# A change to a kernel

A Trainium2 kernel in raw Bass. Each change is traced through the code before it is run; then its result is given, and at the end why.

## The inputs

From the reference program:

~~~python
kernel_name = 'mk_flamingo_gated_d2_seqx_r4_308b7f'
~~~

The reference program's inputs, by name, type and shape:

~~~text
x: float32 [4, 512, 512]
ctx_1024: float32 [4, 512, 256]
fside_BxSx2_0: float32 [4, 512, 2]
g_xattn: float32 [2]
g_ffn: float32 [2]
L0_xattn_in_proj_w: float32 [512, 256]
L0_xattn_conv_w: float32 [512, 1, 4]
L0_xattn_conv_b: float32 [512]
L0_xattn_x_proj_w: float32 [48, 512]
L0_xattn_dt_proj_w: float32 [512, 16]
L0_xattn_dt_proj_b: float32 [512]
L0_xattn_A_log: float32 [512, 16]
L0_xattn_D: float32 [512]
L0_ffn_gate_w: float32 [512, 16]
L0_ffn_expert_bias: float32 [16]
L0_ffn_shared_gate_w: float32 [512, 256]
L0_ffn_shared_up_w: float32 [512, 256]
L0_ffn_shared_down_w: float32 [256, 512]
L0_ffn_experts_gate_up: float32 [16, 512, 512]
L0_ffn_experts_down: float32 [16, 256, 512]
L1_xattn_Wq: float32 [512, 512]
L1_xattn_Wkv: float32 [256, 1024]
L1_xattn_Wout: float32 [512, 512]
L1_xattn_bout: float32 [512]
L1_ffn_w1: float32 [2048, 512]
L1_ffn_w2: float32 [512, 2048]
~~~

## The kernel

This version passes the check below. Parts that the changes do not touch are left out, as marked.

~~~python
from contextlib import ExitStack
import numpy as np
import concourse.bass as bass
from concourse import mybir
F32 = mybir.dt.float32
BF16 = mybir.dt.bfloat16
I32 = mybir.dt.int32
U32 = mybir.dt.uint32
U8 = mybir.dt.uint8
ALU = mybir.AluOpType
ACT = mybir.ActivationFunctionType
AX = mybir.AxisListType
P = 128
B, L, D = 4, 512, 512
DC = 256
T = B * L
NT = T // P
TB = L // P
KD = D // P
KC = DC // P
E4 = D // P
NS = 16
R = 16
EPS = 1e-5
LN_VAR = 2 * NT + 1
LN_RSTD = 2 * NT + 2
LN_READY = 2 * NT + 3
def mamba(nc, x_sb, ident, tg, a, bc_dram):
    JOBS = 2 * E4
    STEPS = NS // 4
    with ExitStack() as ctx:
        def sb(name, shape, dt=F32):
            return ctx.enter_context(nc.sbuf_tensor("m_" + name, shape, dt))
        def sem(name):
            return ctx.enter_context(nc.semaphore("m_" + name))
# ... lines 36 to 45 left out
        stats = sb("stats", [P, NT, 6])
        mv = sb("mv", [P, NT, 2])
        rstd = sb("rstd", [P, NT])
        nmr = sb("nmr", [P, NT])
# ... lines 50 to 65 left out
        py = [ctx.enter_context(nc.psum_tensor(f"m_y{i}", [P, L], F32)) for i in range(E4)]
# ... lines 67 to 75 left out
        s_ln = sem("ln_steps")
        s_sd = sem("ln_std")
# ... lines 78 to 92 left out
        s_q = sem("series_steps")
# ... lines 94 to 153 left out
        def _(pool):
            pool.memset(xpad[:, :, 0:3], 0.0).then_inc(s_pad, 1)
            pool.memset(dA[:], 0.0).then_inc(s_dz, 1)
            def prep_b(b):
# ... lines 158 to 163 left out
                pool.tensor_tensor(dt[:, p], dt[:, p], ll[:], ALU.add).then_inc(s_dt, 1)
# ... lines 165 to 192 left out
        def _(act):
            act.wait_ge(s_wld, 16 * 8)
            act.activation(negA[:], negA[:], ACT.Exp).then_inc(s_negA0, 1)
            act.wait_ge(s_ln, LN_VAR)
            act.activation(rstd[:], rstd[:], ACT.Sqrt).then_inc(s_sd, 1)
            act.wait_ge(s_pad, 1)
            def prep_a(b):
                p = b % 2
                if b == 0:
                    act.wait_ge(s_ln, LN_READY)
                for et in range(E4):
# ... lines 204 to 206 left out
                    act.activation(xpad[:, et, 3:3 + L], pp[et % 2][:], ACT.Copy).then_inc(s_xc, 1)
                if b >= 2:
                    act.wait_ge(s_g, E4 * (b - 1))
                for t in range(TB):
                    n = b * TB + t
                    act.activation(gate[:, p, t], x_sb[:, n], ACT.Silu, scale=rstd[:, n:n + 1],
                                   bias=nmr[:, n:n + 1]).then_inc(s_gate, 1)
                if b >= 2:
                    act.wait_ge(s_y0, E4 * (b - 1))
                for et in range(E4):
                    act.wait_ge(s_cv, 4 * (E4 * b + et + 1))
                    act.activation(u[:, p, et], conv[:, et], ACT.Silu, bias=conv_b[:, et:et + 1]).then_inc(s_u, 1)
# ... lines 219 to 222 left out
                act.activation(xdbl[:, p, :], px[0:R + 2 * NS, :], ACT.Copy).then_inc(s_xdc, 1)
            def prep_b(b):
                for et in range(E4):
                    act.wait_ge(s_dtp, E4 * b + et + 1)
                    if b >= 1 and et == 0:
                        act.wait_ge(s_m, b)
                        act.wait_ge(s_q, 4 * b)
                    act.activation(ee[:, et], pp[et % 2][:], ACT.Abs, bias=dt_b[:, et:et + 1]).then_inc(s_abs, 1)
                act.wait_ge(s_abs, E4 * (b + 1))
                act.activation(ee[:], ee[:], ACT.Exp, scale=-1.0).then_inc(s_e, 1)
# ... lines 233 to 235 left out
                act.activation(ll[:], ee[:], ACT.Ln, bias=1.0).then_inc(s_l, 1)
            def step(b, i):
                for k in range(2):
                    for et in range(E4):
# ... lines 240 to 242 left out
                        for m in range(2):
                            last = act.activation(dA[:, et % 2, m, 1:L], dt[:, b % 2, et, 1:L], ACT.Exp,
                                                  scale=negA[:, bass.ds(i * 4 + (et * NS + k * 2 + m), 1)])
# ... lines 246 to 250 left out
            for b in range(B):
# ... lines 252 to 259 left out
                if b + 1 < B:
# ... lines 261 to 263 left out
                if b + 1 < B:
                    prep_b(b + 1)
        @block.vector
        def _(dve):
            for t in range(NT):
                dve.bn_stats(stats[:, t], x_sb[:, t]).then_inc(s_ln, 1)
            dve.wait_ge(s_ln, NT)
            for t in range(NT):
                dve.bn_aggr(mv[:, t], stats[:, t]).then_inc(s_ln, 1)
            dve.wait_ge(s_ln, 2 * NT)
            dve.tensor_scalar(rstd[:], mv[:, :, 1], EPS, None, ALU.add).then_inc(s_ln, 1)
            dve.wait_ge(s_sd, 1)
            dve.reciprocal(rstd[:], rstd[:]).then_inc(s_ln, 1)
            dve.wait_ge(s_ln, LN_RSTD)
            dve.scalar_tensor_tensor(nmr[:], mv[:, :, 0], -1.0, rstd[:], ALU.mult, ALU.mult).then_inc(s_ln, 1)
# ... lines 279 to 282 left out
            def prep_a(b):
                for et in range(E4):
# ... lines 285 to 287 left out
                    for k in range(4):
# ... lines 289 to 291 left out
                        else:
                            dve.wait_ge(s_cv, 4 * (E4 * b + et) + k)
                            dve.scalar_tensor_tensor(conv[:, et], xpad[:, et, k:k + L], conv_w[:, et, k:k + 1],
                                                     conv[:, et], ALU.mult, ALU.add).then_inc(s_cv, 1)
            def prep_b(b):
                p = b % 2
                for et in range(E4):
                    dve.wait_ge(s_abs, E4 * b + et + 1)
                    dve.tensor_scalar(dt[:, p, et], pp[et % 2][:], dt_b[:, et:et + 1], 0.0, ALU.add, ALU.max)\
# ... lines 301 to 303 left out
                dve.tensor_scalar(conv[:], ee[:], -0.25, None, ALU.mult).then_inc(s_q, 1)
                for k, c in enumerate((1.0 / 3, -0.5, 1.0)):
                    dve.wait_ge(s_q, 4 * b + k + 1)
                    dve.scalar_tensor_tensor(conv[:], conv[:], c, ee[:], ALU.add, ALU.mult).then_inc(s_q, 1)
                dve.wait_ge(s_q, 4 * b + 4)
# ... lines 309 to 311 left out
            def scan(b, i, k, et):
# ... lines 313 to 317 left out
                dve.tensor_tensor_scan(hs[:, et % 2].rearrange("p s l -> p (s l)"),
                                       dA[:, et % 2].rearrange("p s l -> p (s l)"),
                                       dBu[:, et % 2].rearrange("p s l -> p (s l)"), 0.0, ALU.mult, ALU.add)\
# ... lines 321 to 334 left out
            def finish(b):
                for et in range(E4):
                    dve.wait_ge(s_y, (b + 1) * STEPS * JOBS - E4 + et + 1)
                    dve.wait_ge(s_gate, TB * (b + 1))
# ... lines 339 to 341 left out
                    if et >= 1:
                        add(b, et - 1)
                add(b, E4 - 1)
            def add(b, et):
                dve.wait_ge(s_t, E4 * b + et + 1)
                xv = x_sb[:, b * TB:(b + 1) * TB, et * P:(et + 1) * P]
                dve.scalar_tensor_tensor(xv, pt[:], tg[:, 0:1], xv, ALU.mult, ALU.add).then_inc(s_add, 1)
            prep_a(0)
            prep_b(0)
            for b in range(B):
# ... lines 352 to 358 left out
                if b + 1 < B:
# ... lines 360 to 363 left out
                if b + 1 < B:
                    prep_b(b + 1)
        @block.tensor
        def _(pe):
# ... lines 368 to 412 left out
            for b in range(B):
# ... lines 414 to 420 left out
                if b + 1 < B:
# ... lines 422 to 424 left out
                for et in range(E4):
# ... lines 426 to 428 left out
                    for t in range(TB):
                        last = pe.transpose(pt[:, t, :], ty[:, et % 2, t * P:(t + 1) * P], ident[:])
                    last.then_inc(s_t, 1)
                if b + 1 < B:
                    prep_b(b + 1)
NE = 16
# ... lines 435 to 438 left out
def moe(nc, x_sb, ident, tg, a, xg_dram, yg_dram, s_zero):
    with ExitStack() as ctx:
        def sb(name, shape, dt=F32):
            return ctx.enter_context(nc.sbuf_tensor("e_" + name, shape, dt))
        def sem(name):
            return ctx.enter_context(nc.semaphore("e_" + name))
        xn = sb("xn", [P, NT, D])
        xnT = sb("xnT", [P, KD, T])
        stats = sb("stats", [P, NT, 6])
        mv = sb("mv", [P, NT, 2])
        rstd = sb("rstd", [P, NT])
        nmr = sb("nmr", [P, NT])
        w_gate = sb("w_gate", [P, KD, NE])
        bias = sb("bias", [P, NE])
# ... lines 453 to 455 left out
        ws1 = sb("ws1", [P, KD, 2 * F])
        ws2 = sb("ws2", [P, KF, D])
        w1 = sb("w1", [P, RING, KD, 2 * F])
        w2 = sb("w2", [P, RING, KF, D])
        xg = sb("xg", [P, 2, D])
        xgT = sb("xgT", [P, 2, KD, P])
# ... lines 462 to 464 left out
        yo = sb("yo", [P, 2, D])
# ... lines 466 to 487 left out
        yk = xn[:, 0:4].rearrange("p (t k) d -> p t k d", k=2)
        pxt = [ctx.enter_context(nc.psum_tensor(f"e_xt{i}", [P, KD, P], F32)) for i in range(2)]
        pgu = [ctx.enter_context(nc.psum_tensor(f"e_gu{i}", [P, 2 * F], F32)) for i in range(2)]
        pht = ctx.enter_context(nc.psum_tensor("e_ht", [P, 4, P], F32))
        pyo = [ctx.enter_context(nc.psum_tensor(f"e_y{i}", [P, D], F32)) for i in range(2)]
        prt = ctx.enter_context(nc.psum_tensor("e_rt", [P, 2, NT, NE], F32))
        s_w = sem("weights_loaded")
        s_ln = sem("ln_steps")
        s_sd = sem("ln_std")
        s_xn = sem("normalised")
        s_xt = sem("x_transposed")
        s_xtc = sem("x_transposed_copied")
# ... lines 500 to 522 left out
        def _(sp):
            sp.dma_start(w_gate[:], a["gate_w"].rearrange("(k p) e -> p k e", p=P)).then_inc(s_w, 16)
            sp.dma_start(bias[:], a["ex_bias"].partition_broadcast(P)).then_inc(s_w, 16)
# ... lines 526 to 552 left out
        def _(pool):
            pool.wait_ge(s_slot, 1)
            pool.wait_ge(s_zero, 16)
            for k in range(2):
                for t in range(NT):
                    pool.indirect_dma_start(xg_dram.rearrange("j p d -> (j p) d"),
                                            bass.IndirectOffsetOnAxis(ap=slot[:, k, t:t + 1], axis=0),
                                            xn[:, t, :], None).then_inc(s_sct, 16)
# ... lines 561 to 581 left out
        def _(act):
            act.wait_ge(s_ln, LN_VAR)
            act.activation(rstd[:], rstd[:], ACT.Sqrt).then_inc(s_sd, 1)
            act.wait_ge(s_ln, LN_READY)
            for t in range(NT):
                act.activation(xn[:, t], x_sb[:, t], ACT.Identity, scale=rstd[:, t:t + 1], bias=nmr[:, t:t + 1])\
                    .then_inc(s_xn, 1)
# ... lines 589 to 597 left out
            def tile(j, par, more=True):
                act.wait_ge(s_xt, NT + 1 + j)
                act.wait_ge(s_gu, NT + j - 1)
                act.activation(xgT[:, par], pxt[par][:], ACT.Copy).then_inc(s_xtc, 1)
# ... lines 602 to 621 left out
        def _(dve):
            for t in range(NT):
                dve.bn_stats(stats[:, t], x_sb[:, t]).then_inc(s_ln, 1)
            dve.wait_ge(s_ln, NT)
            for t in range(NT):
                dve.bn_aggr(mv[:, t], stats[:, t]).then_inc(s_ln, 1)
            dve.wait_ge(s_ln, 2 * NT)
            dve.tensor_scalar(rstd[:], mv[:, :, 1], EPS, None, ALU.add).then_inc(s_ln, 1)
            dve.wait_ge(s_sd, 1)
            dve.reciprocal(rstd[:], rstd[:]).then_inc(s_ln, 1)
            dve.wait_ge(s_ln, LN_RSTD)
            dve.scalar_tensor_tensor(nmr[:], mv[:, :, 0], -1.0, rstd[:], ALU.mult, ALU.mult).then_inc(s_ln, 1)
# ... lines 634 to 636 left out
            for t in range(NT):
                dve.wait_ge(s_xt, t + 1)
                dve.tensor_copy(xnT[:, :, t * P:(t + 1) * P], pxt[t % 2][:]).then_inc(s_xtc, 1)
# ... lines 640 to 645 left out
            done(dve.tensor_tensor(biased[:], score[:], bias[:].unsqueeze(1).broadcast_to([P, NT, NE]), ALU.add))
# ... lines 647 to 657 left out
            done(dve.tensor_tensor(member[:], onehot[:, 0], onehot[:, 1], ALU.add))
# ... lines 659 to 661 left out
            for t in range(NT):
                done(dve.tensor_tensor(cum[:, t + 1], cum[:, t], tot[:, t], ALU.add))
            done(dve.tensor_scalar(cnti[:, 0], cum[:, NT], float(P - 1), None, ALU.add))
# ... lines 665 to 667 left out
            done(dve.tensor_tensor_scan(cnt[:, 1], cnt[:, 3], cnt[:, 0], 0.0, ALU.mult, ALU.add))
            done(dve.tensor_tensor(cnt[:, 2], cnt[:, 1], cnt[:, 0], ALU.subtract))
# ... lines 670 to 672 left out
            done(dve.tensor_reduce(ejf[:], over[:], AX.X, ALU.add))
            dve.tensor_scalar(ej[:], ejf[:], float(NE - 1), None, ALU.min).then_inc(s_ej, 1)
            dve.tensor_scalar(ends[:], cnt[:, 1], float(NT), None, ALU.add).then_inc(s_ej, 1)
            done(dve.tensor_tensor(pos[:], prt[:, 0], cum[:, 0:NT], ALU.add))
            done(dve.tensor_tensor(pos[:], pos[:], cnt[:, 2].unsqueeze(1).broadcast_to([P, NT, NE]), ALU.add))
# ... lines 678 to 681 left out
            for k in range(2):
                dve.tensor_reduce(slotf[:, k], prod[:, k], AX.X, ALU.add)
                last = dve.tensor_reduce(sk[:, k], prod[:, 2 + k], AX.X, ALU.add)
            done(last)
            dve.tensor_copy(slot[:], slotf[:]).then_inc(s_slot, 1)
            done(dve.tensor_tensor(den[:], sk[:, 0], sk[:, 1], ALU.add))
            done(dve.tensor_scalar(den[:], den[:], 1e-20, None, ALU.add))
            done(dve.reciprocal(den[:], den[:]))
            for k in range(2):
                last = dve.scalar_tensor_tensor(wk[:, k], sk[:, k], tg[:, 0:1], den[:], ALU.mult, ALU.mult)
# ... lines 692 to 697 left out
            def hidden_copy(n, par):
# ... lines 699 to 701 left out
                dve.tensor_copy(hT[:, par], pht[:, 2 * par:2 * par + 2]).then_inc(s_htc, 1)
            def shared_out(t):
                dve.wait_ge(s_y, t + 1)
                dve.scalar_tensor_tensor(x_sb[:, t], pyo[t % 2][:], tg[:, 0:1], x_sb[:, t], ALU.mult, ALU.add)\
# ... lines 706 to 731 left out
            for t in range(NT):
                dve.wait_ge(s_gat[t % 2], 32 * (t // 2 + 1))
                for k in range(2):
                    if k == 1:
                        dve.wait_ge(s_cmb, 2 * t + 1)
                    dve.scalar_tensor_tensor(x_sb[:, t], yk[:, t % 2, k], wk[:, k, t:t + 1], x_sb[:, t],
                                             ALU.mult, ALU.add).then_inc(s_cmb, 1)
        def logits_tile(pe, t):
            pe.wait_ge(s_xtc, t + 1)
            for k in range(KD):
                last = pe.matmul(prt[:, 0, t], xnT[:, k, t * P:(t + 1) * P], w_gate[:, k], start=(k == 0),
                                 stop=(k == KD - 1))
            return last
        @block.tensor
        def _(pe):
            pe.wait_ge(s_w, 16 * 7)
            for t in range(NT):
                pe.wait_ge(s_xn, t + 1)
                if t >= 2:
                    pe.wait_ge(s_xtc, t - 1)
                for k in range(KD):
                    last = pe.transpose(pxt[t % 2][:, k], xn[:, t, k * P:(k + 1) * P], ident[:])
                last.then_inc(s_xt, 1)
# ... lines 755 to 757 left out
            def up(n, lhs, rhs, par):
                if not (isinstance(n, int) and n < 2):
                    pe.wait_ge(s_hm, n - 1)
                for k in range(KD):
                    last = pe.matmul(pgu[par][:], lhs(k), rhs(k), start=(k == 0), stop=(k == KD - 1))
                last.then_inc(s_gu, 1)
            def turn(n, par):
# ... lines 765 to 767 left out
                for k in range(KF):
                    last = pe.transpose(pht[:, 2 * par + k], hm[:, par, k * P:(k + 1) * P], ident[:])
# ... lines 770 to 794 left out
            def fetch(j, par, nload):
                pe.wait_ge(s_ld[par], nload)
                if not (isinstance(j, int) and j < 2):
                    pe.wait_ge(s_xtc, NT + j - 1)
                for k in range(KD):
                    last = pe.transpose(pxt[par][:, k], xg[:, par, k * P:(k + 1) * P], ident[:])
                last.then_inc(s_xt, 1)
            def routed_up(j, par, e):
                pe.wait_ge(s_wr, e + 1)
                pe.wait_ge(s_xtc, NT + j + 1)
# ... lines 805 to 833 left out
NG = B * NH // G4
# ... lines 835 to 839 left out
MAGIC = 12582912.0
VW = HD + 1
def attention_inputs(nc, x_sb, ident, a, qk_dram, v_dram):
    ITEMS = 2 * KD
    N = B * ITEMS
    with ExitStack() as ctx:
        def sb(name, shape, dt=F32):
            return ctx.enter_context(nc.sbuf_tensor("q_" + name, shape, dt))
        def sem(name):
            return ctx.enter_context(nc.semaphore("q_" + name))
        stats = sb("stats", [P, NT, 6])
        mv = sb("mv", [P, NT, 2])
        rstd = sb("rstd", [P, NT])
        nmr = sb("nmr", [P, NT])
        xn = sb("xn", [P, 2, D])
        xnT = sb("xnT", [P, KD, T])
        ctxT = sb("ctxT", [P, KC, T])
        wq = sb("wq", [P, KD, D])
        wkv = sb("wkv", [P, KC, 2 * D])
# ... lines 859 to 871 left out
        pxt = [ctx.enter_context(nc.psum_tensor(f"q_xt{i}", [P, KD, P], F32)) for i in range(2)]
# ... lines 873 to 876 left out
        s_ln = sem("ln_steps")
        s_sd = sem("ln_std")
        s_xn = sem("normalised")
        s_xt = sem("x_transposed")
        s_xtc = sem("x_transposed_copied")
# ... lines 882 to 905 left out
        def _(sp):
# ... lines 907 to 913 left out
            for t in range(NT):
                sp.wait_ge(s_vc, t + 1)
                sp.dma_start(v_dram[(t // TB) * 8:(t // TB + 1) * 8, :, t % TB, :].rearrange("g p c -> p g c"),
# ... lines 917 to 922 left out
            with sp.Fori(0, B) as i:
# ... lines 924 to 929 left out
        def run(eng, steps, lag):
            for m in range(ITEMS):
                steps(0, m)
            with eng.Fori(1, B) as i:
                for m in range(ITEMS):
                    steps(i, m)
            for m in range(lag):
                steps(B, m)
        def at(i, m, k):
            if m >= k:
                return (i, m - k) if not isinstance(i, int) or i < B else None
# ... lines 941 to 944 left out
        def _(pool):
            pool.memset(va[:, :, :, HD:VW], 1.0).then_inc(s_one, 1)
            def steps(i, m):
                if it := at(i, m, 1):
# ... lines 949 to 952 left out
                    pool.tensor_tensor(qr[:, r], t1[:, r], t2[:, r], ALU.add).then_inc(s_qr, 1)
# ... lines 954 to 956 left out
                    pool.tensor_tensor(r1[:, r], qr[:, r], parts[:, r, 0], ALU.subtract).then_inc(s_r1, 1)
                if it := at(i, m, 2):
                    n, r = it[0] * ITEMS + it[1], it[1] % 4
                    pool.wait_ge(s_p2, n + 1)
                    pool.tensor_tensor(parts[:, r, 2], r1[:, r], parts[:, r, 1], ALU.subtract).then_inc(s_p3, 1)
            run(pool, steps, 2)
        @block.scalar
        def _(act):
            act.wait_ge(s_ln, LN_VAR)
            act.activation(rstd[:], rstd[:], ACT.Sqrt).then_inc(s_sd, 1)
            act.wait_ge(s_one, 1)
            for t in range(NT):
# ... lines 969 to 971 left out
                act.activation(va[:, t % 2, :, 0:HD], pv[t % 2][:], ACT.Copy).then_inc(s_vc, 1)
            act.wait_ge(s_ln, LN_READY)
            for t in range(NT):
                if t >= 2:
                    act.wait_ge(s_xt, t - 1)
                act.activation(xn[:, t % 2], x_sb[:, t], ACT.Identity, scale=rstd[:, t:t + 1], bias=nmr[:, t:t + 1])\
                    .then_inc(s_xn, 1)
            act.wait_ge(s_a, 5)
            act.activation(ang[:], ang[:], ACT.Sin).then_inc(s_sin, 1)
            def steps(i, m):
                if at(i, m, 0):
# ... lines 983 to 987 left out
                    act.activation(qs[:, m % 4], pq[m % 2][:], ACT.Copy, scale=SCALE if m % 2 == 0 else 1.0)\
                        .then_inc(s_qc, 1)
                if it := at(i, m, 1):
# ... lines 991 to 994 left out
                    act.activation(parts[:, r, 0], qr[:, r], ACT.Copy).then_inc(s_p1, 1)
                if it := at(i, m, 2):
                    n, r = it[0] * ITEMS + it[1], it[1] % 4
                    act.wait_ge(s_r1, n + 1)
                    act.activation(parts[:, r, 1], r1[:, r], ACT.Copy).then_inc(s_p2, 1)
            run(act, steps, 2)
        @block.vector
        def _(dve):
            for t in range(NT):
                dve.bn_stats(stats[:, t], x_sb[:, t]).then_inc(s_ln, 1)
            dve.wait_ge(s_ln, NT)
            for t in range(NT):
                dve.bn_aggr(mv[:, t], stats[:, t]).then_inc(s_ln, 1)
            dve.wait_ge(s_ln, 2 * NT)
            dve.tensor_scalar(rstd[:], mv[:, :, 1], EPS, None, ALU.add).then_inc(s_ln, 1)
            dve.wait_ge(s_sd, 1)
            dve.reciprocal(rstd[:], rstd[:]).then_inc(s_ln, 1)
            dve.wait_ge(s_ln, LN_RSTD)
            dve.scalar_tensor_tensor(nmr[:], mv[:, :, 0], -1.0, rstd[:], ALU.mult, ALU.mult).then_inc(s_ln, 1)
            for b in range(B):
                dve.wait_ge(s_ang, b + 1)
                cols = slice(b * L, (b + 1) * L)
                dve.tensor_copy(ang[:, 1, cols], pw[b % 2][:])
                dve.tensor_scalar(ang[:, 0, cols], pw[b % 2][:], float(np.pi / 2), None, ALU.add).then_inc(s_ar, 1)
            dve.wait_ge(s_ar, B)
            dve.tensor_scalar(turns[:], ang[:], 1.0 / TWO_PI, MAGIC, ALU.mult, ALU.add).then_inc(s_a, 1)
            dve.wait_ge(s_a, 1)
            dve.tensor_scalar(turns[:], turns[:], MAGIC, None, ALU.subtract).then_inc(s_a, 1)
            dve.wait_ge(s_a, 2)
            dve.scalar_tensor_tensor(ang[:], turns[:], -TURN_HIGH, ang[:], ALU.mult, ALU.add).then_inc(s_a, 1)
            dve.wait_ge(s_a, 3)
            dve.scalar_tensor_tensor(ang[:], turns[:], -TURN_LOW, ang[:], ALU.mult, ALU.add).then_inc(s_a, 1)
            dve.wait_ge(s_a, 4)
            dve.tensor_scalar(ang[:], ang[:], SIN_MAX, -SIN_MAX, ALU.min, ALU.max).then_inc(s_a, 1)
            for t in range(NT):
                dve.wait_ge(s_xt, t + 1)
                dve.tensor_copy(xnT[:, :, t * P:(t + 1) * P], pxt[t % 2][:]).then_inc(s_xtc, 1)
# ... lines 1032 to 1049 left out
        def _(pe):
            pe.wait_ge(s_w, 16 * 7)
            for b in range(B):
# ... lines 1053 to 1055 left out
            for t in range(NT):
                if t >= 2:
                    pe.wait_ge(s_vc, t - 1)
                for k in range(KC):
                    last = pe.matmul(pv[t % 2][:].rearrange("p h d -> p (h d)"), ctxT[:, k, t * P:(t + 1) * P],
                                     wkv[:, k, D:2 * D], start=(k == 0), stop=(k == KC - 1))
                last.then_inc(s_vm, 1)
            for t in range(NT):
                pe.wait_ge(s_xn, t + 1)
                if t >= 2:
                    pe.wait_ge(s_xtc, t - 1)
                for k in range(KD):
                    last = pe.transpose(pxt[t % 2][:, k], xn[:, t % 2, k * P:(k + 1) * P], ident[:])
                last.then_inc(s_xt, 1)
            pe.wait_ge(s_xtc, NT)
            pe.wait_ge(s_tab, 1)
            def steps(i, m):
                if at(i, m, 0):
                    n = i * ITEMS + m
                    ft = slice(m // 2 * P, (m // 2 + 1) * P)
                    if late(n, 2):
                        pe.wait_ge(s_qc, n - 1)
                    w, src, kn = (wq, xnT, KD) if m % 2 == 0 else (wkv, ctxT, KC)
# ... lines 1079 to 1093 left out
def attention(nc, ident, identb, a, qk_dram, v_dram, m_dram, at_dram, wo, bo, w1, s_last):
    RG = 4
    with ExitStack() as ctx:
        def sb(name, shape, dt=F32):
            return ctx.enter_context(nc.sbuf_tensor("a_" + name, shape, dt))
        def sem(name):
            return ctx.enter_context(nc.semaphore("a_" + name))
        qs = sb("qs", [P, RG, G4, L], BF16)
        ks = sb("ks", [P, RG, G4, L], BF16)
        va = sb("va", [P, RG, TB, G4 * VW])
        pr = sb("pr", [P, 2, G4, TB, L])
        mx = sb("mx", [P, 2, G4 * TB])
        mr = sb("mr", [P, 2, G4 * TB])
        m3 = sb("m3", [P, 2, P // (G4 * TB), G4 * TB], BF16)
        mT = sb("mT", [3 * G4 * TB, 2, P], BF16)
# ... lines 1109 to 1111 left out
        rd = sb("rd", [P, 2, TB, G4])
        rw = sb("rw", [P, 2, TB, G4, 32])
# ... lines 1114 to 1156 left out
        def _(sp):
            sp.dma_start(sel[:], a["sel"]).then_inc(s_sel, 16)
            def load_qk(i, r):
# ... lines 1160 to 1162 left out
                for j, (qp, kp) in enumerate(zip(Q_PART, K_PART)):
                    rows = slice(j * HD, (j + 1) * HD)
                    for m, (dst, part) in enumerate(((qs, qp), (ks, kp))):
# ... lines 1166 to 1198 left out
        def _(pool):
# ... lines 1200 to 1203 left out
            def repeat(i, r):
# ... lines 1205 to 1208 left out
                pool.tensor_tensor(rw[:, r % 2], rd[:, r % 2].unsqueeze(3).broadcast_to([P, TB, G4, 32]),
                                   ones[:].rearrange("p (t h c) -> p t h c", t=TB, h=G4), ALU.mult).then_inc(s_rw, 1)
# ... lines 1211 to 1222 left out
        def _(act):
            def copy_max(i, r):
# ... lines 1225 to 1228 left out
                act.activation(mT[:, r % 2], pmt[0:3 * G4 * TB], ACT.Copy).then_inc(s_mc, 1)
            def exps(i, r, h):
                g = no(i, r)
                for kt in range(TB):
                    act.wait_ge(s_t, g * 16 + (h * TB + kt + 1))
# ... lines 1234 to 1236 left out
            def copy_values(i, r):
# ... lines 1238 to 1242 left out
                act.activation(aT[:, r % 2], ppv[:], ACT.Copy).then_inc(s_pc, 1)
# ... lines 1244 to 1255 left out
        def _(dve):
# ... lines 1257 to 1259 left out
            def maxes(i, r, h):
                g = no(i, r)
                for c in range(2):
                    dve.wait_ge(s_s, g * 8 + (h * 2 + c + 1))
                    dve.tensor_reduce(mx[:, r % 2, h * TB + 2 * c:h * TB + 2 * c + 2], psc[c][:], AX.X, ALU.max)\
                        .then_inc(s_mx, 1)
            def split(i, r):
# ... lines 1267 to 1272 left out
                dve.scalar_tensor_tensor(mr[:, r2], mx[:, r2], -1.0, m3[:, r2, 0], ALU.mult, ALU.subtract)\
# ... lines 1274 to 1277 left out
                dve.tensor_tensor(m3[:, r2, 2], mr[:, r2], m3[:, r2, 1], ALU.subtract).then_inc(s_n, 1)
            def recip(i, r):
# ... lines 1280 to 1283 left out
                dve.reciprocal(rd[:, r % 2], pmi[:, 0:TB * G4].rearrange("p (t h) -> p t h", h=G4)).then_inc(s_r, 1)
            def normalise(i, r):
                g, r2 = no(i, r), r % 2
                dve.wait_ge(s_w, g + 1)
                if after(i, r, 2):
                    dve.wait_ge(s_o[r2], 64 * (i * (RG // 2) + r // 2))
                dve.tensor_tensor(an[:, r2], aT[:, r2], pmi[:], ALU.mult).then_inc(s_a, 1)
            def step(i, r):
                for h in range(G4):
# ... lines 1293 to 1296 left out
                    if h == 2 and after(i, r, 2):
                        normalise(i, r - 2)
# ... lines 1299 to 1305 left out
            for r in (-2, -1):
                recip(NG // RG, r)
                normalise(NG // RG, r)
        @block.tensor
        def _(pe):
# ... lines 1311 to 1331 left out
            def by_key(i, r, h, kt):
# ... lines 1333 to 1335 left out
                if h >= 1 or kt >= 2 or after(i, r, 1):
                    pe.wait_ge(s_e, g * 16 + (h * TB + kt - 1))
                pe.matmul(pst[kt % 2][:], ks[0:KM, ring, h, kt * P:(kt + 1) * P], qs[0:KM, ring, h],
                          start=True, stop=True).then_inc(s_t, 1)
            def values(i, r, kt):
# ... lines 1341 to 1346 left out
                for h in range(G4):
                    last = pe.matmul(ppv[32 * h:32 * h + VW], va[:, ring, kt, h * VW:(h + 1) * VW],
                                     pr[:, r % 2, h, kt], start=(kt == 0), stop=(kt == TB - 1),
                                     tile_position=(0, 32 * h))
                if kt == TB - 1:
                    last.then_inc(s_pv, 1)
            def denominators(i, r):
# ... lines 1354 to 1358 left out
                for t in range(TB):
# ... lines 1360 to 1362 left out
            def spread(i, r):
                pe.wait_ge(s_rw, no(i, r) + 1)
                for t in range(TB):
# ... lines 1366 to 1368 left out
            def step(i, r):
                for h in range(G4):
                    for kt in range(TB):
# ... lines 1372 to 1388 left out
            for kt in range(TB):
# ... lines 1390 to 1393 left out
FF = 2048
KH = FF // P
QMAX, QMIN = 127.0, -128.0
def attention_out_and_ffn(nc, x_sb, ident, identb, tg, a, wo, bo, w1, s_w, at_dram, out):
    with ExitStack() as ctx:
        def sb(name, shape, dt=F32):
            return ctx.enter_context(nc.sbuf_tensor("f_" + name, shape, dt))
        def sem(name):
            return ctx.enter_context(nc.semaphore("f_" + name))
        at = sb("at", [P, 2, KD, L])
        w2 = sb("w2", [P, KH, D])
        w1q = sb("w1q", [P, KD, FF], BF16)
        w2q = sb("w2q", [P, KH, D], BF16)
        ones = sb("ones", [P, P])
        ssq = sb("ssq", [P, 2])
        sd = sb("sd", [P, 2])
        rms = sb("rms", [P, 2])
        back = sb("back", [P, 2])
        stats = sb("stats", [P, NT, 6])
        mv = sb("mv", [P, NT, 2])
        rstd = sb("rstd", [P, NT])
        nmr = sb("nmr", [P, NT])
        xn = w1[:].rearrange("p k (t d) -> p (k t) d", d=D)
        am = sb("am", [P, NT + 2])
        c1r = sb("c1r", [P, 2])
        sc = sb("sc", [P, NT])
        magic = sb("magic", [P, 2])
        xq = w2[:].rearrange("p t d -> p (t d)").bitcast(BF16)[:, 0:NT * D].rearrange("p (t d) -> p t d", d=D)
        xqT = sb("xqT", [P, KD, T], BF16)
        h = sb("h", [P, 2, FF])
# ... lines 1424 to 1426 left out
        hq = sb("hq", [P, 2, FF], BF16)
        hqT = sb("hqT", [P, 2, KH, P], BF16)
        pup = [ctx.enter_context(nc.psum_tensor(f"f_u{i}", [P, 2, L], F32)) for i in range(2)]
        pht = ctx.enter_context(nc.psum_tensor("f_t", [P, KH, P], BF16))
        pdn = [ctx.enter_context(nc.psum_tensor(f"f_d{i}", [P, D], F32)) for i in range(2)]
        s_w2 = sem("w2_loaded")
        s_at = [sem(f"attention_loaded{i}") for i in range(2)]
        s_c = sem("constants_set")
        s_xb = sem("bias_added")
        s_po = sem("attention_projected")
        s_xa = sem("attention_added")
        s_sq = sem("squares_summed")
        s_ms = sem("mean_squares")
        s_sd = sem("weight_std")
        s_k = sem("scale_steps")
        s_q = sem("weight_rounding")
        s_ln = sem("ln_steps")
        s_lsd = sem("ln_std")
        s_xn = sem("normalised")
        s_am = sem("token_scale_steps")
        s_c1 = sem("first_scale")
        s_xs = sem("x_scaled")
        s_xq = sem("x_rounded")
        s_xt = sem("x_transposed")
        s_xtc = sem("x_transposed_copied")
        s_up = sem("up_done")
        s_h = sem("gelu_done")
        s_a2 = sem("hidden_scale_steps")
        s_v = sem("hidden_scaled")
        s_cl = sem("hidden_clamped")
        s_hq = sem("hidden_rounded")
        s_ht = sem("hidden_transposed")
        s_htc = sem("hidden_copied")
# ... lines 1460 to 1465 stand in the diff
            for i in range(lag // 2 + 1):
                for r in range(2):
                    step(i, r)
            with eng.Fori(lag // 2 + 1, NT // 2) as i:
                for r in range(2):
                    step(i, r)
            for i in range(NT // 2, NT // 2 + lag // 2):
                for r in range(2):
                    step(i, r)
        def has(i, r, k):
            return not isinstance(i, int) or 0 <= i * 2 + r - k < NT
        @block.sync
        def _(sp):
            for b in range(2):
                sp.dma_start(at[:, b], at_dram[b].rearrange("(k p) t -> p k t", p=P)).then_inc(s_at[b], 16)
            sp.dma_start(w2[:], a["w2T"].rearrange("(k p) e -> p k e", p=P)).then_inc(s_w2, 16)
            for b in range(2, B):
                sp.wait_ge(s_po, TB * (b - 1))
                sp.dma_start(at[:, b % 2], at_dram[b].rearrange("(k p) t -> p k t", p=P)).then_inc(s_at[b % 2], 16)
            with sp.Fori(0, NT) as t:
                sp.wait_ge(s_x, t + 1)
                sp.dma_start(out.rearrange("(t p) d -> t p d", p=P)[bass.ds(t, 1)].rearrange("o p d -> (o p) d"),
                             x_sb[:, bass.ds(t, 1), :].rearrange("p o d -> p (o d)")).then_inc(s_o, 16)
            sp.wait_ge(s_o, 16 * NT)
        @block.gpsimd
        def _(pool):
            pool.memset(ones[:], 1.0).then_inc(s_c, 1)
            pool.memset(magic[:, 0:1], MAGIC).then_inc(s_c, 1)
            pool.memset(magic[:, 1:2], -MAGIC).then_inc(s_c, 1)
            pool.wait_ge(s_k, 1)
            for t in range(NT):
                pool.tensor_tensor(x_sb[:, t], x_sb[:, t], bo[:], ALU.add).then_inc(s_xb, 1)
        @block.scalar
        def _(act):
            act.wait_ge(s_w, 48)
            act.activation(w1q[:], w1[:], ACT.Square, accum_out=ssq[:, 0:1]).then_inc(s_sq, 1)
            act.wait_ge(s_w2, 16)
            act.activation(w2q[:], w2[:], ACT.Square, accum_out=ssq[:, 1:2]).then_inc(s_sq, 1)
            act.wait_ge(s_k, 2)
            act.activation(sd[:], sd[:], ACT.Sqrt).then_inc(s_sd, 1)
            act.wait_ge(s_k, 3)
            act.wait_ge(s_c, 3)
            for n, (w, wq) in enumerate(((w1, w1q), (w2, w2q))):
# ... lines 1509 to 1529 stand in the diff
                    act.wait_ge(s_ht, u + 1)
                    if has(i, r, 4):
                        act.wait_ge(s_dn, u - 1)
                    act.activation(hqT[:, r], pht[:], ACT.Copy).then_inc(s_htc, 1)
                if has(i, r, 1):
                    act.wait_ge(s_a2, v * 5 + 4)
                    act.activation(h[:, 1 - r], h[:, 1 - r], ACT.Identity, scale=sc2[:, 1 - r], bias=magic[:, 0:1])\
                        .then_inc(s_v, 1)
                if has(i, r, 0):
                    for c in range(2):
                        act.wait_ge(s_c1, t + 1)
                        act.wait_ge(s_up, t * 2 + (c + 1))
                        if c == 0 and has(i, r, 2):
                            act.wait_ge(s_hq, t - 1)
                        act.activation(h[:, r, c * 2 * L:(c + 1) * 2 * L], pup[c][:].rearrange("p a l -> p (a l)"),
                                       ACT.Gelu, scale=c1r[:, r:r + 1]).then_inc(s_h, 1)
            run(act, step, 2)
        @block.vector
# ... lines 1548 to 1598 stand in the diff
                    q = 1 - r
                    dve.wait_ge(s_v, v + 1)
                    dve.tensor_scalar(h[:, q], h[:, q], MAGIC + QMAX, MAGIC + QMIN, ALU.min, ALU.max).then_inc(s_cl, 1)
                    dve.wait_ge(s_cl, v + 1)
                    if has(i, r, 3):
                        dve.wait_ge(s_ht, v - 1)
                    dve.tensor_scalar(hq[:, q], h[:, q], MAGIC, None, ALU.subtract).then_inc(s_hq, 1)
                if has(i, r, 2):
                    dve.wait_ge(s_dn, u + 1)
                    xt = x_sb[:, bass.ds(u, 1), :].rearrange("p o d -> p (o d)")
                    dve.scalar_tensor_tensor(xt, pdn[r][:], c2[:, r], xt, ALU.mult, ALU.add).then_inc(s_x, 1)
                if has(i, r, 0):
                    dve.wait_ge(s_h, t * 2 + 2)
                    if has(i, r, -2):
                        dve.tensor_tensor(c1r[:, r:r + 1], am[:, bass.ds(t + 2, 1)], back[:, 0:1], ALU.mult)\
                            .then_inc(s_c1, 1)
                    if has(i, r, 2):
                        dve.wait_ge(s_v, t - 1)
                    dve.tensor_reduce(am2[:, r], h[:, r], AX.X, ALU.max, apply_absolute_value=True).then_inc(s_a2, 1)
                    dve.wait_ge(s_a2, t * 5 + 1)
                    dve.tensor_scalar(am2[:, r], am2[:, r], EPS, None, ALU.max).then_inc(s_a2, 1)
                    dve.wait_ge(s_a2, t * 5 + 2)
                    dve.reciprocal(sc2[:, r], am2[:, r]).then_inc(s_a2, 1)
                    dve.wait_ge(s_a2, t * 5 + 3)
                    dve.tensor_scalar(sc2[:, r], sc2[:, r], QMAX, None, ALU.mult).then_inc(s_a2, 1)
                    if has(i, r, 2):
                        dve.wait_ge(s_x, t - 1)
                    dve.tensor_scalar(c2[:, r], am2[:, r], back[:, 1:2], None, ALU.mult).then_inc(s_a2, 1)
            run(dve, step, 2)
        @block.tensor
        def _(pe):
            pe.wait_ge(s_w, 48)
            pe.wait_ge(s_c, 3)
            for t in range(NT):
                b = t // TB
                if t % TB == 0:
                    pe.wait_ge(s_at[b % 2], 16 * (b // 2 + 1))
                if t >= 2:
                    pe.wait_ge(s_xa, t - 1)
                for k in range(KD):
                    last = pe.matmul(pdn[t % 2][:], at[:, b % 2, k, (t % TB) * P:(t % TB + 1) * P], wo[:, k],
                                     start=(k == 0), stop=(k == KD - 1))
                last.then_inc(s_po, 1)
                if t == RMS_AT:
# ... lines 1643 to 1649 stand in the diff
                    last = pe.transpose(pht[:, KH // 2 * (t % 2) + k], xq[:, t, k * P:(k + 1) * P], identb[:])
                last.then_inc(s_xt, 1)
            pe.wait_ge(s_xtc, NT)
            def step(i, r):
                t, u = i * 2 + r, i * 2 + (r - 2)
                if has(i, r, 2):
                    pe.wait_ge(s_hq, u + 1)
                    if has(i, r, 3):
                        pe.wait_ge(s_htc, u)
                    for k in range(KH):
                        last = pe.transpose(pht[:, k], hq[:, r, k * P:(k + 1) * P], identb[:])
                    last.then_inc(s_ht, 1)
                if has(i, r, 0):
                    for c in range(2):
                        if has(i, r, 1):
                            pe.wait_ge(s_h, t * 2 + (c - 1))
                        for q in range(2):
                            f = (2 * c + q) * L
                            for k in range(KD):
                                last = pe.matmul(pup[c][:, q], xqT[:, k, bass.ds(t * P, P)], w1q[:, k, f:f + L],
                                                 start=(k == 0), stop=(k == KD - 1))
                        last.then_inc(s_up, 1)
                if has(i, r, 2):
                    pe.wait_ge(s_htc, u + 1)
                    if has(i, r, 4):
                        pe.wait_ge(s_x, u - 1)
                    for k in range(KH):
                        last = pe.matmul(pdn[r][:], hqT[:, r, k], w2q[:, k], start=(k == 0), stop=(k == KH - 1))
                    last.then_inc(s_dn, 1)
            run(pe, step, 2)
def build(nc, a, out):
    def dram(name, shape, dt=F32):
        return nc.dram_tensor(name, shape, dt, kind="Internal").ap()
    bc_dram = dram("bc_dram", (B, 2 * NS, L))
    xg_dram = dram("xg_dram", (ST, P, D))
    yg_dram = dram("yg_dram", (ST, P, D))
    qk_dram = dram("qk_dram", (2, 3, B, KD, P, L), BF16)
    v_dram = dram("v_dram", (NG, P, TB, G4 * VW))
    m_dram = dram("m_dram", (NG, 3 * G4 * TB, P), BF16)
    at_dram = dram("at_dram", (B, D, L))
    with ExitStack() as ctx:
        x_sb = ctx.enter_context(nc.sbuf_tensor("x_sb", [P, NT, D], F32))
        ident = ctx.enter_context(nc.sbuf_tensor("ident_sb", [P, P], F32))
        identb = ctx.enter_context(nc.sbuf_tensor("identb_sb", [P, P], BF16))
        tg = ctx.enter_context(nc.sbuf_tensor("tg_sb", [P, 4], F32))
        zeros = ctx.enter_context(nc.sbuf_tensor("zeros_sb", [P, D], F32))
# ... lines 1696 to 1698 left out
        with nc.Block() as block:
            @block.gpsimd
            def _(pool):
                pool.memset(zeros[:], 0.0).then_inc(s_z, 1)
                pool.wait_ge(s_z, 1)
                pool.dma_start(xg_dram.rearrange("j p d -> p j d"),
                               zeros[:].unsqueeze(1).broadcast_to([P, ST, D])).then_inc(s_zero, 16)
            @block.sync
            def _(sp):
                sp.dma_start(tg[:, 0:2], a["g_xattn"].partition_broadcast(P)).then_inc(s_x, 16)
                sp.dma_start(tg[:, 2:4], a["g_ffn"].partition_broadcast(P)).then_inc(s_x, 16)
                sp.dma_start(ident[:], a["ident"]).then_inc(s_x, 16)
                sp.dma_start(x_sb[:], a["x"].rearrange("(t p) d -> p t d", p=P)).then_inc(s_x, 16)
            @block.scalar
            def _(act):
                act.wait_ge(s_x, 64)
                act.activation(tg[:], tg[:], ACT.Tanh)
                act.activation(identb[:], ident[:], ACT.Copy)
        mamba(nc, x_sb, ident, tg[:, 0:1], a, bc_dram)
        moe(nc, x_sb, ident, tg[:, 2:3], a, xg_dram, yg_dram, s_zero)
# ... lines 1719 to 1723 left out
        attention_inputs(nc, x_sb, ident, a, qk_dram, v_dram)
        wo = ctx.enter_context(nc.sbuf_tensor("wo_sb", [P, KD, D], F32))
        bo = ctx.enter_context(nc.sbuf_tensor("bo_sb", [P, D], F32))
        w1 = ctx.enter_context(nc.sbuf_tensor("w1_sb", [P, KD, FF], F32))
        s_last = ctx.enter_context(nc.semaphore("last_weights_loaded"))
        attention(nc, ident, identb, a, qk_dram, v_dram, m_dram, at_dram, wo, bo, w1, s_last)
        attention_out_and_ffn(nc, x_sb, ident, identb, tg[:, 1:4:2], a, wo, bo, w1, s_last, at_dram, out)
def laid_out(z):
    def cols(v):
        return v.reshape(E4, P).T
    return {
        "x": z["x"].reshape(T, D),
# ... lines 1736 to 1741 left out
        "conv_b": cols(z["L0_xattn_conv_b"]),
        "xp_wT": z["L0_xattn_x_proj_w"].T,
        "dt_wT": z["L0_xattn_dt_proj_w"].T,
        "dt_b": cols(z["L0_xattn_dt_proj_b"]),
        "A_log": z["L0_xattn_A_log"],
        "Dv": cols(z["L0_xattn_D"]),
# ... lines 1748 to 1781 left out
def kernel(**inputs):
# ... lines 1783 to 1789 left out
    out = nc.dram_tensor("out_0", (T, D), F32, kind="ExternalOutput").ap()
    build(nc, a, out)
    r = run_bass_kernel_spmd(nc, [arrays], core_ids=[0])
    return r.results[0]["out_0"].reshape(B, L, D)
~~~

## The check

Each version is built for the chip and then run in the instruction-level simulator with its race detector on. The run must end, and the outputs must be finite and agree with the reference within bounds. A version can fail by a data race, a semaphore race, a deadlock, NaN or inf, wrong values, a read of memory that it has not written, or a refusal by the build. The simulator fills memory that was never written with NaN and refuses most reads of bytes that still belong to an earlier tile.

## Change 1, to the kernel above

~~~diff
--- before.py
+++ after.py
@@ -1460,6 +1460,7 @@
         s_dn = sem("down_done")
         s_x = sem("x_ready")
         s_o = sem("stored")
+        SEQ = 2 * TB + 3
         RMS_AT = 6
         block = ctx.enter_context(nc.Block())
         def run(eng, step, lag):
@@ -1509,21 +1510,31 @@
                 act.activation(w[:], w[:], ACT.Identity, scale=rms[:, n:n + 1], bias=magic[:, 0:1]).then_inc(s_q, 1)
                 act.wait_ge(s_q, 2 * n + 1)
                 act.activation(wq[:], w[:], ACT.Sign, bias=magic[:, 1:2]).then_inc(s_q, 1)
-            act.wait_ge(s_ln, LN_VAR)
-            act.activation(rstd[:], rstd[:], ACT.Sqrt).then_inc(s_lsd, 1)
-            act.wait_ge(s_ln, LN_READY)
-            act.wait_ge(s_q, 4)
-            for t in range(NT):
-                act.activation(xn[:, t], x_sb[:, t], ACT.Identity, scale=rstd[:, t:t + 1], bias=nmr[:, t:t + 1])\
-                    .then_inc(s_xn, 1)
-            act.wait_ge(s_am, 4)
-            for t in range(NT):
-                act.activation(xn[:, t], xn[:, t], ACT.Identity, scale=sc[:, t:t + 1], bias=magic[:, 0:1])\
-                    .then_inc(s_xs, 1)
-            for t in range(NT):
-                act.wait_ge(s_xt, t + 1)
-                act.activation(xqT[:, :, t * P:(t + 1) * P], pht[:, KH // 2 * (t % 2):KH // 2 * (t % 2) + KD], ACT.Copy)\
-                    .then_inc(s_xtc, 1)
+            def normalise(b):
+                cols = slice(b * TB, (b + 1) * TB)
+                act.wait_ge(s_ln, SEQ * b + SEQ - 2)
+                act.activation(rstd[:, cols], rstd[:, cols], ACT.Sqrt).then_inc(s_lsd, 1)
+                act.wait_ge(s_ln, SEQ * b + SEQ)
+                for t in range(b * TB, (b + 1) * TB):
+                    act.activation(xn[:, t], x_sb[:, t], ACT.Identity, scale=rstd[:, t:t + 1], bias=nmr[:, t:t + 1])\
+                        .then_inc(s_xn, 1)
+            def scale(b):
+                act.wait_ge(s_am, 4 * b + 4)
+                for t in range(b * TB, (b + 1) * TB):
+                    act.activation(xn[:, t], xn[:, t], ACT.Identity, scale=sc[:, t:t + 1], bias=magic[:, 0:1])\
+                        .then_inc(s_xs, 1)
+            def copy_x(b):
+                for t in range(b * TB, (b + 1) * TB):
+                    act.wait_ge(s_xt, t + 1)
+                    act.activation(xqT[:, :, t * P:(t + 1) * P],
+                                   pht[:, KH // 2 * (t % 2):KH // 2 * (t % 2) + KD], ACT.Copy).then_inc(s_xtc, 1)
+            for b in range(B + 3):
+                if b < B:
+                    normalise(b)
+                if 1 <= b <= B:
+                    scale(b - 1)
+                if b >= 3:
+                    copy_x(b - 3)
             def step(i, r):
                 t, v, u = i * 2 + r, i * 2 + (r - 1), i * 2 + (r - 2)
                 if has(i, r, 2):
@@ -1548,51 +1559,74 @@
         def _(dve):
             dve.wait_ge(s_w, 48)
             dve.tensor_scalar(bo[:], bo[:], tg[:, 0:1], None, ALU.mult).then_inc(s_k, 1)
-            for t in range(NT):
+            dve.memset(am[:, NT:NT + 2], 1.0)
+            def add(t):
                 dve.wait_ge(s_po, t + 1)
                 dve.wait_ge(s_xb, t + 1)
                 dve.scalar_tensor_tensor(x_sb[:, t], pdn[t % 2][:], tg[:, 0:1], x_sb[:, t], ALU.mult, ALU.add)\
                     .then_inc(s_xa, 1)
-                if t == RMS_AT:
-                    dve.wait_ge(s_ms, 1)
-                    dve.tensor_scalar(sd[:], pup[0][:, 0, 0:2], 1.0 / (D * FF), EPS, ALU.mult, ALU.max).then_inc(s_k, 1)
-                    dve.wait_ge(s_sd, 1)
-                    dve.reciprocal(rms[:], sd[:]).then_inc(s_k, 1)
-                    dve.tensor_scalar(back[:], sd[:], 1.0 / QMAX, None, ALU.mult).then_inc(s_k, 1)
-                    dve.wait_ge(s_k, 4)
-                    dve.tensor_scalar(back[:, 1:2], back[:, 1:2], tg[:, 1:2], None, ALU.mult).then_inc(s_k, 1)
-            for t in range(NT):
-                dve.wait_ge(s_xa, t + 1)
-                dve.bn_stats(stats[:, t], x_sb[:, t]).then_inc(s_ln, 1)
-            dve.wait_ge(s_ln, NT)
-            for t in range(NT):
-                dve.bn_aggr(mv[:, t], stats[:, t]).then_inc(s_ln, 1)
-            dve.wait_ge(s_ln, 2 * NT)
-            dve.tensor_scalar(rstd[:], mv[:, :, 1], EPS, None, ALU.add).then_inc(s_ln, 1)
-            dve.wait_ge(s_lsd, 1)
-            dve.reciprocal(rstd[:], rstd[:]).then_inc(s_ln, 1)
-            dve.wait_ge(s_ln, LN_RSTD)
-            dve.scalar_tensor_tensor(nmr[:], mv[:, :, 0], -1.0, rstd[:], ALU.mult, ALU.mult).then_inc(s_ln, 1)
-            dve.memset(am[:, NT:NT + 2], 1.0)
-            for t in range(NT):
-                dve.wait_ge(s_xn, t + 1)
-                last = dve.tensor_reduce(am[:, t:t + 1], xn[:, t], AX.X, ALU.max, apply_absolute_value=True)
-            last.then_inc(s_am, 1)
-            dve.wait_ge(s_am, 1)
-            dve.tensor_scalar(am[:], am[:], EPS, None, ALU.max).then_inc(s_am, 1)
-            dve.wait_ge(s_am, 2)
-            dve.reciprocal(sc[:], am[:, 0:NT]).then_inc(s_am, 1)
-            dve.wait_ge(s_am, 3)
-            dve.tensor_scalar(sc[:], sc[:], QMAX, None, ALU.mult).then_inc(s_am, 1)
+            def weight_rms():
+                dve.wait_ge(s_ms, 1)
+                dve.tensor_scalar(sd[:], pup[0][:, 0, 0:2], 1.0 / (D * FF), EPS, ALU.mult, ALU.max).then_inc(s_k, 1)
+                dve.wait_ge(s_sd, 1)
+                dve.reciprocal(rms[:], sd[:]).then_inc(s_k, 1)
+                dve.tensor_scalar(back[:], sd[:], 1.0 / QMAX, None, ALU.mult).then_inc(s_k, 1)
+                dve.wait_ge(s_k, 4)
+                dve.tensor_scalar(back[:, 1:2], back[:, 1:2], tg[:, 1:2], None, ALU.mult).then_inc(s_k, 1)
+            def variance(b):
+                tiles = range(b * TB, (b + 1) * TB)
+                dve.wait_ge(s_xa, (b + 1) * TB)
+                for t in tiles:
+                    dve.bn_stats(stats[:, t], x_sb[:, t]).then_inc(s_ln, 1)
+                dve.wait_ge(s_ln, SEQ * b + TB)
+                for t in tiles:
+                    dve.bn_aggr(mv[:, t], stats[:, t]).then_inc(s_ln, 1)
+                dve.wait_ge(s_ln, SEQ * b + 2 * TB)
+                cols = slice(b * TB, (b + 1) * TB)
+                dve.tensor_scalar(rstd[:, cols], mv[:, cols, 1], EPS, None, ALU.add).then_inc(s_ln, 1)
+            def scales(b):
+                for t in range(b * TB, (b + 1) * TB):
+                    dve.wait_ge(s_xn, t + 1)
+                    last = dve.tensor_reduce(am[:, t:t + 1], xn[:, t], AX.X, ALU.max, apply_absolute_value=True)
+                last.then_inc(s_am, 1)
+                cols = slice(b * TB, (b + 1) * TB)
+                dve.wait_ge(s_am, 4 * b + 1)
+                dve.tensor_scalar(am[:, cols], am[:, cols], EPS, None, ALU.max).then_inc(s_am, 1)
+                dve.wait_ge(s_am, 4 * b + 2)
+                dve.reciprocal(sc[:, cols], am[:, cols]).then_inc(s_am, 1)
+                dve.wait_ge(s_am, 4 * b + 3)
+                dve.tensor_scalar(sc[:, cols], sc[:, cols], QMAX, None, ALU.mult).then_inc(s_am, 1)
+            def inverse(b):
+                cols = slice(b * TB, (b + 1) * TB)
+                dve.wait_ge(s_lsd, b + 1)
+                dve.reciprocal(rstd[:, cols], rstd[:, cols]).then_inc(s_ln, 1)
+                dve.wait_ge(s_ln, SEQ * b + SEQ - 1)
+                dve.scalar_tensor_tensor(nmr[:, cols], mv[:, cols, 0], -1.0, rstd[:, cols], ALU.mult, ALU.mult)\
+                    .then_inc(s_ln, 1)
+            def rounded(b):
+                tiles = range(b * TB, (b + 1) * TB)
+                for t in tiles:
+                    dve.wait_ge(s_xs, t + 1)
+                    dve.tensor_scalar(xn[:, t], xn[:, t], MAGIC + QMAX, MAGIC + QMIN, ALU.min, ALU.max).then_inc(s_xq, 1)
+                for k, t in enumerate(tiles):
+                    dve.wait_ge(s_xq, 2 * TB * b + k + 1)
+                    dve.tensor_scalar(xq[:, t], xn[:, t], MAGIC, None, ALU.subtract).then_inc(s_xq, 1)
+            for b in range(B + 3):
+                if b < B:
+                    for t in range(b * TB, (b + 1) * TB):
+                        add(t)
+                        if t == RMS_AT:
+                            weight_rms()
+                if 1 <= b <= B:
+                    variance(b - 1)
+                if 2 <= b <= B + 1:
+                    scales(b - 2)
+                if 1 <= b <= B:
+                    inverse(b - 1)
+                if b >= 3:
+                    rounded(b - 3)
             dve.wait_ge(s_k, 5)
             dve.tensor_scalar(c1r[:], am[:, 0:2], back[:, 0:1], None, ALU.mult).then_inc(s_c1, 2)
-            dve.wait_ge(s_q, 4)
-            for t in range(NT):
-                dve.wait_ge(s_xs, t + 1)
-                dve.tensor_scalar(xn[:, t], xn[:, t], MAGIC + QMAX, MAGIC + QMIN, ALU.min, ALU.max).then_inc(s_xq, 1)
-            for t in range(NT):
-                dve.wait_ge(s_xq, t + 1)
-                dve.tensor_scalar(xq[:, t], xn[:, t], MAGIC, None, ALU.subtract).then_inc(s_xq, 1)
             def step(i, r):
                 t, v, u = i * 2 + r, i * 2 + (r - 1), i * 2 + (r - 2)
                 if has(i, r, 1):
@@ -1643,7 +1677,7 @@
                     pe.wait_ge(s_sq, 2)
                     pe.matmul(pup[0][:, 0, 0:2], ones[:], ssq[:], start=True, stop=True).then_inc(s_ms, 1)
             for t in range(NT):
-                pe.wait_ge(s_xq, NT + t + 1)
+                pe.wait_ge(s_xq, 2 * TB * (t // TB) + TB + t % TB + 1)
                 if t >= 2:
                     pe.wait_ge(s_xtc, t - 1)
                 for k in range(KD):
~~~

### Trace

1. Hunks in diff order.
- `SEQ = 2 * TB + 3` is a new Python constant, 11 with TB = 4.
- ACT: the whole-tensor sequence becomes `normalise(b)`, `scale(b)`, `copy_x(b)` in a loop over 7 trips. It touches x_sb, rstd, nmr, xn (alias of w1), sc, magic, pht, xqT, s_ln, s_lsd, s_xn, s_am, s_xs, s_xt and s_xtc. `act.wait_ge(s_q, 4)` disappears.
- DVE: `add`, `weight_rms`, `variance`, `scales`, `inverse`, `rounded` run in a skewed loop. The memset of am[:, 16:18] moves to the front, the EPS clamp covers only `cols`, and `dve.wait_ge(s_q, 4)` disappears.
- PE: the transpose wait on s_xq becomes `2 * TB * (t // TB) + TB + t % TB + 1`.

2. Count of s_ln. `variance(0)` adds 4 stats, 4 aggr and 1 add, giving 9. Its own waits are 4 and 8. ACT waits `SEQ * b + SEQ - 2` = 9. `inverse(0)` brings 10, waits 10, then brings 11; ACT waits 11. Does `variance(1)` start from 11? DVE trip 1 runs variance(0) then inverse(0); variance(1) is in trip 2, so yes: 15, 19, 20, waits 15 and 19, ACT 20, then 21 and 22. Batch 3 starts at 33: 37, 41, 42, 43, 44, with ACT waiting 42 and 44. Only DVE increments s_ln, and every batch matches.

3. Count of s_am. `scales(b)` adds one at the last reduce, then three steps: waits 4b+1, 4b+2, 4b+3, ending at 4b+4, which is what `scale(b)` awaits. For b = 3 the end is 16. The three reduces without increments precede `last` on the same queue, and VectorE is strict FIFO in the Trainium skill's PSUM page. The later clamp reads columns of all four after the wait on the last one. Passing code has the same shape (`tensor_reduce(slotf...)`, then only `done(last)`), so the detector takes the later completion as covering the earlier.

4. Count of s_xq. `rounded(b)` adds 4 clamps and 4 subtracts, 8 per batch. For b = 0 the subtract for k = 0 waits 1, and for k = 3 waits 4. For b = 2 the base is 16: clamps 17..20, waits 17..20, subtracts 21..24. PE at t = 0 waits 0+4+0+1 = 5, the first subtract; t = 3 waits 8; t = 4 waits 13; t = 9 waits 16+4+1+1 = 22; t = 15 waits 24+4+3+1 = 32, the total. All exact.

5. Can ACT and DVE wait on each other for ever?
- DVE trip 0: add 0..3. Trip 1: add 4, 5, 6, weight_rms, add 7. weight_rms waits s_ms, which PE gives after s_sq = 2 from ACT; ACT has nothing before that except loads. DVE then waits s_sd, which ACT gives after s_k 2. ACT then awaits s_k 3, given by `reciprocal(rms)`.
- Trip 1 goes on: variance(0) reaches 9; inverse(0) waits s_lsd 1, given by ACT after the weight work. ACT needs s_ln 9, already there, then 11.
- ACT trip 1: normalise(1) needs 20, from DVE trip 2 variance(1); then 22 from inverse(1). Before inverse(1), DVE runs scales(0), which waits s_xn 1..4, produced in ACT trip 0. ACT's scale(0) then awaits s_am 4, already issued by DVE.
- DVE trip 3: variance(2) 31; scales(1) needs s_xn 8 (ACT trip 1); inverse(2) needs s_lsd 3 (start of ACT trip 2, gated by 31 only); rounded(0) needs s_xs 4 from ACT trip 1. No cycle.
- ACT trip 3: normalise(3) needs 42 and 44 from DVE trip 4, whose scales(2) needs s_xn 12 from ACT trip 2. scale(2) needs s_am 12 from that trip. copy_x(0) needs PE transposes 0..3, which need rounded(0), already issued before.
- DVE trip 5: scales(3) needs s_xn 16 (ACT trip 3 start); rounded(2) needs s_xs 12 (ACT trip 3, before copy_x(0)). DVE trip 6: rounded(3) needs s_xs 16, from ACT trip 4's scale(3), which needs s_am 16 from DVE trip 5. ACT sits before it in copy_x(0) only, which needs xq of batch 0 and PE.
- PE transposes come after all 16 projections, whose s_xa waits are met by adds ending in DVE trip 3. Those adds precede any rounding awaited by PE. PE's t ≥ 2 wait s_xtc t-1 follows from copy_x in order; for t = 6 it is 5, given by copy_x(1) in ACT trip 4, while copy_x(0) needs only transposes 0..3. The chain ends.

6. The removed `act.wait_ge(s_q, 4)`: does ACT overwrite w1 through xn while the Sign of w1 still reads? s_q goes 1 (Identity w1), 2 (Sign to w1q), 3 (Identity w2), 4 (Sign to w2q). At n = 1 ACT executes `act.wait_ge(s_q, 2 * n + 1)` = 3, so 2 is reached and w1's reader is complete before normalise(0). The still possibly running instruction reads w2, which ACT does not write.

7. The removed `dve.wait_ge(s_q, 4)`: xq lies in w2's first half and DVE writes it in `rounded`. The first such write is in trip 3 after `dve.wait_ge(s_xs, t + 1)`. The incrementing ACT instruction stands behind the Sign of w2 in ACT's strict FIFO queue, and between them ACT waited for s_ln 11, which DVE raises only after s_lsd 1, itself completed behind that Sign. In-order completion orders the write. DVE's xn clamp is likewise after s_xs. PE's later reads of w1q and w2q come after s_xtc 16, also behind both Signs.

8. Ownership of xn tile t. ACT writes it (s_xn), DVE reduces it, s_am 4b+4 lets ACT rewrite, s_xs lets DVE clamp, the s_xq wait lets DVE read it. Each handover has its wait. The ACT rewrite reading its own earlier write passes through s_xn and s_am.

9. Neighbouring columns. While ACT reads rstd, nmr, sc of batch b, DVE writes those of b+1: 0:4 against 4:8, disjoint bytes. ACT's sqrt writes `cols` only. rstd batch b handover: s_ln 11b+9, then s_lsd. x_sb: batch b is complete when `variance(b)` waits s_xa 4(b+1), and Pool's bias write is closed per tile by s_xb before add. ACT reads x_sb after s_ln.

10. am[:, 16:18] is written once by the early memset as 1.0. Its reader is the loop's `am[:, bass.ds(t + 2, 1)]`, far behind self-waits such as s_am. Missing the EPS clamp there changes nothing, since 1.0 exceeds EPS. c1r reads am[:, 0:2] after the s_am waits and s_k 5. All 16 sc and am columns are written in four slices.

11. PSUM. pht halves are 8 × 128 × 2 = 2048 bytes, one bank each. PE's tile t reuses a bank after s_xtc t-1, ACT reads after s_xt t+1. pdn keeps s_po and s_xa. pup[0]'s RMS read ends before DVE gives s_k 2, long before the up matmuls. Operands are the same kinds as before, only sliced; no new space.

12. Nothing found fails. The riskiest access is DVE's xq write over w2 without its own s_q wait, closed by `dve.wait_ge(s_xs, t + 1)` and ACT's order. The arithmetic per tile is unchanged. The forecast is a pass, with a small remainder for the detector's view of that transitive order.

Verdict before the run: it passes the check (chance of passing: 90 in 100).

### Result

The version passed the check.

## Why change 1 passed

A near version deadlocked:

~~~text
DeadlockException: Deadlock detected!
simulate(): machine quiescent with 43 timeline(s) still parked — deadlock:
  core 0 I-10136: parked on SemWait { wait: SyncWait { sync_type: semaphore, id: 251, ant_name: Some("f_ln_std"), wait_mode: sem_ge_imm, wait_value: Some(1), wait_reg: None }, receive_overhead_ns: 7 }
  core 0 I-10558: parked on SemWait { wait: SyncWait { sync_type: semaphore, id: 244, ant_name: Some("f_attention_added"), wait_mode: sem_ge_imm, wait_value: Some(5), wait_reg: None }, receive_overhead_ns: 29 }
[cut]
~~~

From that version to this one:

~~~diff
--- before.py
+++ after.py
@@ -1612,5 +1612,5 @@
                     dve.wait_ge(s_xq, 2 * TB * b + k + 1)
                     dve.tensor_scalar(xq[:, t], xn[:, t], MAGIC, None, ALU.subtract).then_inc(s_xq, 1)
-            for b in range(B + 2):
+            for b in range(B + 3):
                 if b < B:
                     for t in range(b * TB, (b + 1) * TB):
@@ -1618,11 +1618,12 @@
                         if t == RMS_AT:
                             weight_rms()
-                    variance(b)
                 if 1 <= b <= B:
-                    scales(b - 1)
-                if b < B:
-                    inverse(b)
-                if b >= 2:
-                    rounded(b - 2)
+                    variance(b - 1)
+                if 2 <= b <= B + 1:
+                    scales(b - 2)
+                if 1 <= b <= B:
+                    inverse(b - 1)
+                if b >= 3:
+                    rounded(b - 3)
             dve.wait_ge(s_k, 5)
             dve.tensor_scalar(c1r[:], am[:, 0:2], back[:, 0:1], None, ALU.mult).then_inc(s_c1, 2)
~~~

The change is most fragile on the Vector queue. In it, `inverse` waits for an ACT Sqrt that sits behind ACT's weight work. That work stops at `act.wait_ge(s_k, 2)`. `s_k` 2 comes from `weight_rms()`, called at `RMS_AT` = 6, in the loop's trip 1.

The near version ran `variance(b)` and `inverse(b)` in trip b. In trip 0, after adds 0 to 3, the Vector queue stopped at `dve.wait_ge(s_lsd, b + 1)` with value 1. The first parked wait, `f_ln_std` 1, is that one. Add 4 never issued, so `s_xa` stayed at 4. PE at t = 6 runs `pe.wait_ge(s_xa, t - 1)`, value 5, which is the second parked wait, `f_attention_added` 5. PE therefore never reached the mean-square matmul that raises `s_ms`. ACT's own wait is in the cut part of the message, so its place in the cycle is likely, read from the code.

The passing version runs `inverse(b - 1)` under `if 1 <= b <= B:`. Trip 1 issues adds 4 to 7 and `weight_rms()` first. The loop length `B + 3` gives the shifted stages their last trips. The deciding rule comes from the code: each queue runs in order, so the wait for `s_lsd` must follow the instruction that feeds ACT's weight work.

On a chip. No chip run of this version is shown, and a pass in the simulator leaves that open.

The trace in hindsight. The forecast was right. Step 5 decided it: it placed `weight_rms` in trip 1 before `inverse(0)` and followed the skew to the last trip. The recounts agree: `s_ln` ends at 44, `s_am` at 16, `s_xq` at 32, and t = 9 waits 22. Step 12's doubt about the detector's view of the transitive order, for `xq` over w2 after the removed `s_q` wait, is settled for the simulator. No count rested on a left-out line; step 3's comparison with passing code uses `done`, whose definition is left out.

To carry over. When a whole-tensor phase is split into batches woven into an earlier loop, find the trip in which each one-off step such as `weight_rms()` runs. Then check that no wait issued on that queue before it depends on another engine's work that the step feeds.
